# A change to a kernel

A Trainium2 kernel in raw Bass. Each change is traced through the code before it is run; then its result is given, and at the end why.

## The inputs

From the reference program:

~~~python
kernel_name = 'mk_recurrent_d2_jaxref_r8_e56ce1'
~~~

The reference program's inputs, by name, type and shape:

~~~text
L0_attn_x: float32 [4, 512, 128]
L0_attn_Wq: float32 [128, 128]
L0_attn_Wk: float32 [128, 128]
L0_attn_Wv: float32 [128, 128]
L0_attn_Wo: float32 [128, 128]
L0_attn_bo: float32 [128]
L0_attn_lambda_q1: float32 [8]
L0_attn_lambda_k1: float32 [8]
L0_attn_lambda_q2: float32 [8]
L0_attn_lambda_k2: float32 [8]
L0_attn_delta_gain: float32 [8]
L0_attn_cos_head_delta: float32 [8]
L0_attn_cos_logit_scale_raw: float32 []
L0_attn_subln_weight: float32 [16]
L0_ffn_Wqkv: float32 [384, 128]
L0_ffn_bqkv: float32 [384]
L0_ffn_Wo: float32 [128, 128]
L0_ffn_bo: float32 [128]
L0_ffn_g1: float32 [128]
L0_ffn_be1: float32 [128]
L0_ffn_g2: float32 [128]
L0_ffn_be2: float32 [128]
L0_ffn_Wg: float32 [8, 128]
L0_ffn_W1: float32 [8, 128, 512]
L0_ffn_b1: float32 [8, 512]
L0_ffn_W2: float32 [8, 512, 128]
L0_ffn_b2: float32 [8, 128]
L1_attn_in_proj_w: float32 [4, 512, 128]
L1_attn_conv_w: float32 [4, 256, 4]
L1_attn_conv_b: float32 [4, 256]
L1_attn_x_proj_w: float32 [4, 40, 256]
L1_attn_dt_proj_w: float32 [4, 256, 8]
L1_attn_dt_proj_b: float32 [4, 256]
L1_attn_A_log: float32 [4, 256, 16]
L1_attn_D: float32 [4, 256]
L1_attn_out_proj_w: float32 [4, 128, 256]
L1_ffn_router_w: float32 [8, 128]
L1_ffn_rg: float32 [8, 128, 512]
L1_ffn_ru: float32 [8, 128, 512]
L1_ffn_rd: float32 [8, 512, 128]
L1_ffn_sg: float32 [128, 1024]
L1_ffn_su: float32 [128, 1024]
L1_ffn_sd: float32 [1024, 128]
~~~

## The kernel

This version passes the check below. Parts that the changes do not touch are left out, as marked.

~~~python
import concourse.bass as bass
from concourse import mybir
from contextlib import ExitStack
fp32 = mybir.dt.float32
bf16 = mybir.dt.bfloat16
u32 = mybir.dt.uint32
ALU = mybir.AluOpType
ACT = mybir.ActivationFunctionType
AX = mybir.AxisListType
P = 128
B, N, D = 4, 512, 128
T = B * N
# ... lines 13 to 32 left out
def build_stages(nc, A, out):
    keep = ExitStack()
    with keep:
        def sb(stack, name, shape, dtype=fp32):
            return stack.enter_context(nc.sbuf_tensor(name, shape, dtype))
# ... lines 38 to 53 left out
        with keep0:
# ... lines 55 to 402 left out
            with st2:
# ... lines 404 to 438 left out
                sem = lambda name: st2.enter_context(nc.semaphore(name))
# ... lines 440 to 444 left out
                s_cst, s_ones, s_cum, s_rk, s_rows, s_zf, s_scat, s_dch = map(sem, ("consts2", "ones_ready2", "counts_ready", "ranks2", "rows_known2", "rows_cleared2", "scattered2", "vector_steps2"))
# ... lines 446 to 454 left out
                with nc.Block() as block:
# ... lines 456 to 469 left out
                    def _(sp):
# ... lines 471 to 485 left out
                        def turn(q, more):
# ... lines 487 to 506 left out
                    def _(pool):
# ... lines 508 to 535 left out
                        def turn(q, more):
                            for k in range(PER):
                                if k == 2 and more:
                                    pool.wait_ge(s_pvd, unit(q, 4))
                                    copy_v(q * 2 + 2, 0)
                                pool.wait_ge(s_dn, blk(q, k + 1))
                                gather_weights(q, q * PER + (k + AHEAD), k % 2, k + AHEAD)
                            if more:
                                pool.wait_ge(s_pvd, unit(q, 8))
                                copy_v(q * 2 + 3, 1)
# ... lines 546 to 551 left out
                    def _(pe):
# ... lines 553 to 608 left out
                        def turn(q, u):
                            pe.wait_ge(s_pvs, unit(q, u + 1))
                            for t in range(4):
                                last = nc.tensor.transpose(bank_pv[:, P * t:P * t + P], pvs[:, P * t:P * t + P], ident[:, :])
                            last.then_inc(s_pvt, 1)
# ... lines 614 to 746 left out
            with st3:
# ... lines 748 to 763 left out
                sem = lambda name: st3.enter_context(nc.semaphore(name))
# ... lines 765 to 886 left out
        with st4:
# ... lines 888 to 924 left out
            sem = lambda name: st4.enter_context(nc.semaphore(name))
# ... lines 926 to 935 left out
            with nc.Block() as block:
                @block.sync
                def _(sp):
# ... lines 939 to 961 left out
                    def turn(q, more):
                        for i in range(2):
                            if more:
                                sp.wait_ge(s_tc, at(q, 2, i + 1))
                                sp.wait_ge(s_clr, 1)
                                load_rows(q * 2 + (2 + i), i)
                            sp.wait_ge(s_ec, at(q, 2, i + 1))
                            sp.wait_ge(s_clr, 1)
                            for k in range(3):
                                n = min(P, CAP - P * k)
                                sp.dma_start(eo_dram[bass.ds((q * 2 + i) * CAP + P * k, n), :], eo[0:n, i, k, :]).then_inc(s_es[i], 16)
                            if more:
                                load_weights(q * 2 + (2 + i), i)
# ... lines 975 to 1000 left out
                def _(pe):
                    for s in (s_gu, s_od, s_tp, s_gu8, s_ed):
                        pe.sem_inc(s, LEAD)
                    mm = nc.tensor.matmul
# ... lines 1005 to 1061 left out
                def _(act):
# ... lines 1063 to 1080 left out
                    def experts(q, more):
                        for i in range(2):
# ... lines 1083 to 1094 left out
                            nc.scalar.activation(eo[0:CAP - 2 * P, i, 2, :], e_bank[0:CAP - 2 * P, 2, :], ACT.Copy).then_inc(s_ec, 1)
# ... lines 1096 to 1169 left out
        with st5:
            UN = 32
            DR, HR, MR, KR = 8, 8, 8, 4
            DIRECT = 3
            y_bank = [st5.enter_context(nc.psum_tensor(f"y_bank{i}", [P, 512], fp32)) for i in range(2)]
            dbx = [st5.enter_context(nc.psum_tensor(f"dbx{i}", [P, 512], fp32)) for i in range(3)]
            slots = st5.enter_context(nc.psum_tensor("slots", [P, 3, 512], fp32))
            slot = [slots[:, i, :] for i in range(3)]
            dt_dram = nc.dram_tensor("dt_turn", [2, 256, 512], fp32).ap()
# ... lines 1179 to 1189 left out
            dtr = sb(st5, "dtr", [P, 2, 8, 512])
            scaled = sb(st5, "scaled", [P, 2, 4, 8, 4, 32])
            Cc = sb(st5, "Cc", [P, 5, 512])
            Bb = sb(st5, "Bb", [P, 2, 512])
            BT = sb(st5, "BT", [P, 2, 4, 16])
            xc = sb(st5, "xc", [P, 2, 2, 512])
            du = sb(st5, "du", [P, 2, 2, 512])
            spread = sb(st5, "spread_sb", [P, 4, P])
            zs = sb(st5, "zs", [P, 2, 2, 512])
            dt = sb(st5, "dt", [P, 2, 512])
            duT = sb(st5, "duT", [P, 2, 4, 256])
            dbc = sb(st5, "dbc", [41, 512])
            dec = sb(st5, "decay", [P, DR, 512])
            hs = sb(st5, "hs", [P, HR, 512])
            hcm = sb(st5, "hcm", [P, MR, 512])
# ... lines 1205 to 1220 stand in the diff
            for p in range(UN):
                units.append((DIRECT, p // 4) if p % 4 == 3 else main[len(units) - p // 4])
            place = {x: p for p, x in enumerate(units)}
            order_in_main = {x: m for m, x in enumerate(main)}
            at = lambda l, n, per, k: l * (4 * per) + (per * n + k)
            by_parity = lambda l, n, per: l * (2 * per) + per * (n // 2 + 1)
            def wait(engine, semaphore, value):
                if not (isinstance(value, int) and value <= 0):
                    engine.wait_ge(semaphore, value)
            bank_of = [p % 3 for p in range(6)] + [0, 1] + [p % 3 for p in range(24)]
            freed_by = lambda p: max([q for q in range(p) if bank_of[q] == bank_of[p]] + [q - UN for q in range(UN) if bank_of[q] == bank_of[p]])
            first = lambda l, b: isinstance(l, int) and l == 0 and b == 0
# ... lines 1233 to 1241 left out
            with nc.Block() as block:
                @block.sync
                def _(sp):
                    def turn(semaphore, value):
                        if not (isinstance(value, int) and value <= 0):
                            sp.wait_ge(semaphore, value)
                            sp.sem_inc(s_turn, 1)
# ... lines 1249 to 1251 left out
                    def load_z_part(l):
                        sp.dma_start(w_in[:, 256:512], A["w_in"][bass.ds(l, 1), :, 256:512].rearrange("o p e -> p (o e)")).then_inc(s_wz, 16)
                    def load_pre(l):
                        one = lambda x: x[bass.ds(l, 1)]
                        sp.dma_start(w_xp[:, :, :], one(A["w_xp"]).rearrange("o p k e -> p (o k) e")).then_inc(s_wpre, 16)
                        sp.dma_start(w_dt[0:8, :], one(A["w_dt"]).rearrange("o p e -> p (o e)")).then_inc(s_wpre, 16)
                        sp.dma_start(w_dt[40:41, :].rearrange("o (h p) -> o h p", p=P), one(A["pre_cols"])[:, :, 2:4].rearrange("o p h -> o h p"), allow_slow_non_contiguous=True).then_inc(s_wpre, 16)
                        sp.dma_start(pre_cols[:, :], one(A["pre_cols"]).rearrange("o p e -> p (o e)")).then_inc(s_wpre, 16)
                    def load_post(l):
                        sp.dma_start(w_out[:, :, :], A["w_out"][bass.ds(l, 1)].rearrange("o p k e -> p (o k) e")).then_inc(s_wpost, 16)
                    def store_bc(l, n):
                        turn(s_dbc, at(l, n, 1, 1))
                        sp.dma_start(bc_dram[n % 2], dbc[8:40, :]).then_inc(s_bst, 16)
                        turn(s_bst, at(l, n, 16, 16))
# ... lines 1266 to 1268 left out
                    def spread_direct(l, n):
                        turn(s_hc, at(l, n - 1, UN, 0))
                        spread_rows(Bb[:, n % 2, :], n, 4 * DIRECT, s_c3[n % 2])
                        spread_rows(Cc[:, 3 + n % 2, :], n, 16 + 4 * DIRECT, s_c3[n % 2])
                    def spread_c(l, n, k):
                        turn(s_hc, at(l, n - 1, UN, weighed(k, 7)))
                        spread_rows(Cc[:, k, :], n, 16 + 4 * k, s_cb[k])
# ... lines 1276 to 1293 stand in the diff
                        if b == 0:
                            turn(s_wc, l * 4 + 4)
                            load_x_part(l + 1)
                        if b == 3:
                            turn(s_z, at(l, 3, 2, 2))
# ... lines 1299 to 1306 left out
                        if b == 0 and not first(l, b):
                            turn(s_op, at(l, 0, 1, 0))
                            load_post(l)
                        spread_c(l, b + 1, 1)
                    sp.wait_ge(s_zero, 1)
                    load_pre(0)
                    sp.dma_start(a_all[:, :, :], A["a_log"]).then_inc(s_cst, 16)
                    sp.dma_start(d_all[:, :, :], A["d_col"].rearrange("l p h -> p l h")).then_inc(s_cst, 16)
                    sp.dma_start(fold[:, :], A["fold"]).then_inc(s_cst, 16)
                    sp.dma_start(spread[:, :, :], A["spread"]).then_inc(s_cst, 16)
# ... lines 1317 to 1337 stand in the diff
                def _(pool):
                    nc.gpsimd.memset(w_dt[:, :], 0.0).then_inc(s_zero, 1)
                    def gather(t):
# ... lines 1341 to 1343 left out
                    def scale_by_b(l, n, x):
                        j, kk = x % 4, x // 4
                        if x == 0:
                            wait(pool, s_bx, at(l, n - 1, UN, last_of(2) + 1))
                            pool.wait_ge(s_bt, at(l, n, 1, 1))
                            pool.wait_ge(s_dut, at(l, n, 1, 1))
                            pool.sem_inc(s_turn, 1)
                        nc.gpsimd.tensor_scalar(scaled[:, (n + 1) % 2, kk, :, j, :], duT[:, n % 2, kk, :].rearrange("p (g c) -> p g c", c=32),
                                                BT[:, n % 2, kk, 4 + j:5 + j], 1.0, ALU.mult, ALU.mult).then_inc(s_k[1], 1)
                    def weigh(l, b, p):
                        k, g = units[p]
                        pool.wait_ge(s_sc, at(l, b, UN, p + 1))
                        if k == DIRECT:
                            wait(pool, s_fk, at(l, b, 2, g // 4))
                            if g == 0:
                                pool.wait_ge(s_c3[b % 2], by_parity(l, b, 128))
                            nc.gpsimd.tensor_tensor(hck[:, g % KR, :], hs[:, p % HR, :], Cc[:, 3 + b % 2, :], ALU.mult).then_inc(s_hc, 1)
                        else:
                            m, q = order_in_main[k, g], place[k, g - 1]
                            if m % 4 == 1:
                                wait(pool, s_fm, at(l, b, 6, m // 4 - 1))
# ... lines 1365 to 1368 left out
                    def make_tap(l, tap):
# ... lines 1370 to 1372 left out
                        nc.gpsimd.tensor_tensor(w_tap[:, tap, :], w_in[:, 0:256], conv_row[:, tap, :], ALU.mult).then_inc(s_wc, 1)
                    def step(l, b):
                        for p in range(UN):
                            if units[p][0] == DIRECT or units[p][1] % 2 == 1:
                                weigh(l, b, p)
                            if p < 4:
                                for x in range(4 * p, 4 * p + 4) if first(l, b) else (8 + 2 * p, 9 + 2 * p):
                                    scale_by_b(l, b, x)
                            if first(l, b) and p in (4, 6, 8, 10):
                                gather(12 + (p - 4) // 2)
                            if p >= 28:
                                for x in (2 * (p - 28), 2 * (p - 28) + 1):
                                    scale_by_b(l, b + 1, x)
# ... lines 1386 to 1398 stand in the diff
                def _(pe):
                    mm = nc.tensor.matmul
                    def xi(l, n, h, taps, dst=slot):
                        if taps[0] == 0:
                            if h == 1:
                                pe.wait_ge(s_wc, layer(l, n) * 4 + 4)
                                if n >= 4:
                                    pe.wait_ge(s_out, at(l, n - 4, 1, 1))
                                else:
                                    wait(pe, s_out, at(l, n, 1, 1) - 4)
                                if dst is slot:
                                    wait(pe, s_dut, at(l, n, 1, 0))
                        for d in taps:
                            last = mm(dst[h][:, d:512], w_tap[:, 3 - d, P * h:P * h + P], XT[:, n % 4, 0:512 - d], start=(d == 0), stop=(d == 3))
                        if taps[-1] == 3:
                            last.then_inc(s_xi, 1)
                    def z(l, n, h):
                        wait(pe, s_wz, layer(l, n) * 16)
                        pe.wait_ge(s_dut, at(l, n, 1, 1))
                        if h == 1:
                            wait(pe, s_out, at(l, n, 1, -1))
                        elif not first(l, n):
                            pe.wait_ge(s_xc, at(l, n + 1, 2, 2))
                        e = 256 + P * h
                        mm(slot[2 * h][:, :], w_in[:, e:e + P], XT[:, n % 4, :], start=True, stop=True).then_inc(s_z, 1)
                    def x_proj(l, n, h):
                        if h == 0:
                            if not first(l, n):
                                pe.wait_ge(s_zs, at(l, n - 1, 1, 1))
                            pe.wait_ge(s_xc, at(l, n, 2, 2))
                            pe.wait_ge(s_wpre, layer(l, n) * 64 + 64)
                        last = mm(slot[2][0:40, :], w_xp[:, h, :], xc[:, n % 2, h, :], start=(h == 0), stop=(h == 1))
                        if h == 1:
                            last.then_inc(s_xp, 1)
                    def turn_b(l, n):
                        pe.wait_ge(s_dbc, at(l, n, 1, 1))
                        for kk in range(4):
                            last = mm(slot[2][:, 40 * kk:40 * kk + 40], dbc[0:40, P * kk:P * kk + P], ident[0:40, 0:40], start=True, stop=True)
# ... lines 1437 to 1443 stand in the diff
                            pe.wait_ge(s_bt, at(l, n, 1, 1))
                            wait(pe, s_out, at(l, n - 1, 1, 0))
                        else:
                            pe.wait_ge(s_dtc, at(l, n, 1, 2))
                        pe.wait_ge(s_dun, at(l, n, 2, h + 1))
                        for kk in range(4):
                            last = nc.tensor.transpose(slot[2 * h][:, P * kk:P * kk + P], du[:, n % 2, h, P * kk:P * kk + P], ident[:, :])
                        last.then_inc(s_dup, 1)
                    def out_proj(l, b, h):
                        if h == 0:
                            if not (isinstance(l, int) and (l, b) == (3, 3)):
                                pe.wait_ge(s_bt, at(l, b, 1, 3))
                            wait(pe, s_out, at(l, b, 1, 0))
                            pe.wait_ge(s_yv, at(l, b, 2, 2))
                            pe.wait_ge(s_wpost, l * 16 + (0 if b < 0 else 16))
                        last = mm(slot[2][:, :], w_out[:, h, :], zs[:, b % 2, h, :], start=(h == 0), stop=(h == 1))
                        if h == 1:
                            last.then_inc(s_op, 1)
                    def input_of(l, b, p):
                        k, g = units[p]
                        if g == 0:
                            if k == DIRECT:
# ... lines 1466 to 1471 stand in the diff
                        else:
                            for kk in range(4):
                                last = nc.tensor.transpose(dbx[bank_of[p]][:, P * kk:P * kk + P], scaled[:, (b + k) % 2, kk, g, :, :].rearrange("p j c -> p (j c)"), ident[:, :])
                            last.then_inc(s_bx, 1)
                    def start_y(l, b, h):
                        if h == 0:
                            pe.wait_ge(s_dd, l * 2 + 2)
                        wait(pe, s_yv, at(l, b, 2, h - 1))
                        for q in range(4):
                            c = slice(32 * q, 32 * q + 32)
                            last = mm(y_bank[h][c, :], d_diag[:, h, c], xc[:, b % 2, h, :], start=True, stop=False, tile_position=(0, 32 * q), skip_group_check=True)
                        last.then_inc(s_ys, 1)
                    def fold_quad(l, b, k, h):
                        pe.wait_ge(s_hc, at(l, b, UN, weighed(k, 4 * h + 3)))
                        for q in range(4):
                            g = 4 * h + q
                            src = hck[:, g % KR, :] if k == DIRECT else hcm[:, order_in_main[k, g] % MR, :]
                            last = mm(y_bank[h][32 * q:32 * q + 32, :], fold[:, :], src, start=False, stop=((k, h) in ((DIRECT - 1, 0), (DIRECT, 1))), tile_position=(0, 32 * q), skip_group_check=True)
                        last.then_inc(s_fk if k == DIRECT else s_fm, 1)
# ... lines 1491 to 1536 stand in the diff
                    for h in range(2):
                        x_proj(0, 0, h)
                    turn_b(0, 0)
                    for h in range(2):
                        dt_proj(0, 0, h)
# ... lines 1542 to 1556 stand in the diff
                        out_proj(3, 3, h)
                @block.scalar
                def _(act):
                    def silu_xi(l, n, src=slot):
                        act.wait_ge(s_wpre, layer(l, n) * 64 + 64)
                        wait(act, s_ys, at(l, n - 1, 2, 0))
                        for h in (1, 0):
                            act.wait_ge(s_xi, at(l, n, 2, 2 - h))
                            nc.scalar.activation(xc[:, n % 2, h, :], src[h][:, :], ACT.Silu, bias=pre_cols[:, h:h + 1]).then_inc(s_xc, 1)
                    def silu_z(l, b):
                        wait(act, s_op, at(l, b, 1, -1))
                        act.wait_ge(s_z, at(l, b, 2, 2))
# ... lines 1569 to 1575 stand in the diff
                        wait(act, s_k[1], at(l, n - 1, 16, 0))
                        act.wait_ge(s_dup, at(l, n, 2, 2))
                        nc.scalar.activation(duT[:, n % 2, :, :].rearrange("p k (h c) -> p h k c", c=P), slots[:, 0:3:2, :].rearrange("p h (k c) -> p h k c", c=P), ACT.Copy).then_inc(s_dut, 1)
                    def copy_bt(l, n):
                        wait(act, s_k[1], at(l, n - 1, 16, 0))
# ... lines 1581 to 1587 stand in the diff
                        act.wait_ge(s_dun, at(l, n, 2, 2))
                        nc.scalar.activation(dt[:, :, :], slots[:, 0:2, :], ACT.Copy).then_inc(s_dtc, 1)
                    def copy_first_dt(h):
                        act.wait_ge(s_dun, h + 1)
                        nc.scalar.activation(dt[:, h, :], slot[h][:, :], ACT.Copy).then_inc(s_dtc, 1)
                    def exp_dt(l, n):
                        act.wait_ge(s_ab, at(l, n, 2, 1))
                        nc.scalar.activation(dt[:, :, :], dt[:, :, :], ACT.Exp, scale=-1.0).then_inc(s_ab, 1)
# ... lines 1596 to 1598 left out
                    def copy_out(l, b):
                        act.wait_ge(s_op, at(l, b, 1, 1))
                        nc.scalar.activation(XT[:, b % 4, :], slot[2][:, :], ACT.Copy).then_inc(s_out, 1)
                    def scale_by_b(l, n, k, x):
                        j, kk = x % 4, x // 4
                        if x == 0:
                            if k == 0:
                                wait(act, s_bx, at(l, n - 1, UN, last_of(1) + 1))
                                act.wait_ge(s_bt, at(l, n, 1, 1))
                                act.wait_ge(s_dut, at(l, n, 1, 1))
                            else:
                                act.wait_ge(s_bx, at(l, n, UN, last_of(0) + 1))
                        nc.scalar.activation(scaled[:, (n + k) % 2, kk, :, j, :], duT[:, n % 2, kk, :].rearrange("p (g c) -> p g c", c=32),
                                             ACT.Copy, scale=BT[:, n % 2, kk, 4 * k + j:4 * k + j + 1]).then_inc(s_k[k], 1)
# ... lines 1613 to 1631 stand in the diff
                        n = b + 1
                        if b == 0:
                            a_of_layer(l)
                        for w in range(UN):
                            decay(l, b, w)
                            if w == 0 and not first(l, b):
# ... lines 1638 to 1668 stand in the diff
                    copy_bt(0, 0)
                    abs_dt(0, 0)
                    exp_dt(0, 0)
                    log_dt(0, 0)
                    for h in range(2):
# ... lines 1674 to 1698 stand in the diff
                    def make_dt(l, n, h):
                        if h == 0:
                            dve.wait_ge(s_ln, at(l, n, 1, 1))
                        nc.vector.scalar_tensor_tensor(slot[h][:, :], slot[h][:, :], 0.0, dt[:, h, :], ALU.max, ALU.add).then_inc(s_dt, 1)
                    def make_du(l, n, h):
                        if h == 0:
                            wait(dve, s_bx, at(l, n - 1, UN, 0))
                        dve.wait_ge(s_dt, at(l, n, 2, h + 1))
                        dve.wait_ge(s_xc, at(l, n, 2, 2))
                        TT(du[:, n % 2, h, :], slot[h][:, :], xc[:, n % 2, h, :], ALU.mult).then_inc(s_dun, 1)
# ... lines 1709 to 1714 left out
                    def mix(b):
                        dve.wait_ge(s_gath[b], 16 * 2 * 4)
                        for i in range(2):
                            for t in range(4):
                                row = GATE[:, 4 * b + t, :]
                                last = nc.vector.scalar_tensor_tensor(row, back[:, b, i, t, :], share[:, i, 4 * b + t:4 * b + t + 1], row, ALU.mult, ALU.add)
                            last.then_inc(s_fin, 1)
                            dve.wait_ge(s_fin, 2 * b + i + 1)
                    def times_b(l, b, g):
                        p = place[DIRECT, g]
                        if g == 0:
                            dve.wait_ge(s_c3[b % 2], by_parity(l, b, 128))
                        dve.wait_ge(s_bx, at(l, b, UN, p + 1))
                        TT(dbx[bank_of[p]][:, :], dbx[bank_of[p]][:, :], Bb[:, b % 2, :], ALU.mult).then_inc(s_mul, 1)
                    def scan(l, b, p):
                        k, g = units[p]
                        dve.wait_ge(s_dec, at(l, b, UN, p + 1))
                        if k == DIRECT:
# ... lines 1733 to 1735 left out
                        wait(dve, s_hc, at(l, b, UN, hc_after[p - HR] if p >= HR else hc_after[p - HR + UN] - UN))
                        nc.vector.tensor_tensor_scan(hs[:, p % HR, :], dec[:, p % DR, :], dbx[bank_of[p]][:, :], 0.0, ALU.mult, ALU.add).then_inc(s_sc, 1)
                    def step(l, b):
                        n = b + 1
                        for u in range(UN):
# ... lines 1741 to 1766 stand in the diff
                        gate_y(3, 3, h)
        st6 = ExitStack()
        with st6:
            X = sb(st6, "X6", [P, NT, D])
            bank = [st6.enter_context(nc.psum_tensor(f"s6_bank{i}", [P, 4, D], fp32)) for i in range(4)]
            sem = lambda name: st6.enter_context(nc.semaphore(name))
            s_g6 = sem("gate_ready")
            s_t6, s_r6, s_o6 = map(sem, ("s_by_token", "x_steps", "x_transfers"))
# ... lines 1775 to 1802 left out
def laid_out(i):
# ... lines 1804 to 1810 left out
    spread = np.stack([(np.arange(128)[:, None] == 32 * j + part[None] % 32) for j in range(4)], 1).astype(np.float32)
    a = {
# ... lines 1813 to 1832 left out
        "spread": spread, "fold": np.tile(np.eye(32, dtype=np.float32), (4, 1)),
# ... lines 1834 to 1850 left out
~~~

## The check

Each version is built for the chip and then run in the instruction-level simulator with its race detector on. The run must end, and the outputs must be finite and agree with the reference within bounds. A version can fail by a data race, a semaphore race, a deadlock, NaN or inf, wrong values, a read of memory that it has not written, or a refusal by the build. The simulator fills memory that was never written with NaN and refuses most reads of bytes that still belong to an earlier tile.

## Change 1, to the kernel above

~~~diff
--- before.py
+++ after.py
@@ -1205,16 +1205,16 @@
             hck = sb(st5, "hck", [P, KR, 512])
             back = dtr[:, 1, :, :].rearrange("p (b i) (t d) -> p b i t d", i=2, d=D)
             sem = lambda name: st5.enter_context(nc.semaphore(name))
-            s_cst, s_wpre, s_wpost, s_wz, s_zero, s_neg = map(sem, ("consts5", "pre_weights", "post_weights", "z_weights", "w_dt_cleared", "a_steps"))
+            s_cst, s_wpre, s_wpost, s_wz, s_zero = map(sem, ("consts5", "pre_weights", "post_weights", "z_weights", "w_dt_cleared"))
             s_xi, s_z, s_xp, s_btp, s_dtp, s_dup, s_op = map(sem, ("xi_in_psum", "z_in_psum", "xproj_in_psum", "bT_in_psum", "dt_in_psum", "duT_in_psum", "out_in_psum"))
             s_xc, s_zs, s_dbc, s_dut, s_bt, s_ab, s_ln, s_out = map(sem, ("xc_ready", "zs_ready", "dbc_ready", "duT_ready", "bT_ready", "abs_and_exp_ready", "softplus_log", "x_of_layer"))
-            s_ac, s_dd = map(sem, ("a_and_d_of_layer", "d_diag_ready"))
+            s_ac, s_dd = map(sem, ("a_negated_and_of_layer", "d_diag_ready"))
             s_dt, s_dtc, s_dun, s_yv = map(sem, ("dt_in_psum_ready", "dt_copied", "du_ready", "yv_ready"))
             s_k = [sem(f"scaled_by_b{k}") for k in range(3)]
             s_bx, s_mul, s_dec, s_sc, s_hc, s_ys, s_fm, s_fk = map(sem, ("dbx_in_psum", "dbx_times_b", "decay_ready", "scan_done", "hc_ready", "y_started", "hcm_folded", "hck_folded"))
             s_bst, s_dst, s_cb, s_c3 = sem("bc_stored"), sem("dt_stored"), [sem(f"c_spread{k}") for k in range(3)], [sem(f"b3_c3_spread{i}") for i in range(2)]
             s_dtr = [sem(f"dt_spread{i}") for i in range(2)]
-            s_gz, s_fin, s_turn, s_one = map(sem, ("rows_cleared5", "mixture_steps", "turns_taken", "ones_row"))
+            s_gz, s_fin, s_turn, s_dsp, s_dcp = map(sem, ("ones_and_rows_cleared", "mixture_steps", "turns_taken", "first_dt_spread", "first_dtr_ready"))
             s_gath = [sem(f"rows_back{b}") for b in range(B)]
             main = [(k, g) for k in range(DIRECT) for g in range(8)]
             units = []
@@ -1276,18 +1276,12 @@
                     def spread_dt(l, n):
                         turn(s_dtc, at(l, n, 1, 2))
                         sp.dma_start(dt_dram[n % 2].rearrange("(h p) t -> p h t", p=P), dt[:, :, :]).then_inc(s_dst, 16)
-                        turn(s_dst, at(l, n, 16, 32))
+                        turn(s_dst, at(l, n, 16, 0))
                         turn(s_dec, at(l, n - 1, UN, 0))
                         if first(l, n - 1):
                             turn(s_fin, 8)
                         for j in range(4):
                             sp.dma_start(dtr[32 * j:32 * j + 32, n % 2, :, :], dt_dram[n % 2].rearrange("(g c) t -> c g t", c=32)).then_inc(s_dtr[n % 2], 16)
-                    def spread_first_dt(h):
-                        turn(s_dtc, h + 1)
-                        sp.dma_start(dt_dram[0, P * h:P * h + P, :], dt[:, h, :]).then_inc(s_dst, 16)
-                        turn(s_dst, 16 * h + 16)
-                        for j in range(4):
-                            sp.dma_start(dtr[32 * j:32 * j + 32, 0, 4 * h:4 * h + 4, :], dt_dram[0, P * h:P * h + P, :].rearrange("(g c) t -> c g t", c=32)).then_inc(s_dtr[h], 16)
                     def step(l, b):
                         if not first(l, b):
                             spread_c(l, b, 2)
@@ -1317,21 +1311,19 @@
                     load_post(0)
                     store_bc(0, 0)
                     spread_direct(0, 0)
-                    for h in range(2):
-                        spread_first_dt(h)
                     for k in range(DIRECT):
                         spread_c(0, 0, k)
                     for b in range(4):
                         step(0, b)
-                    with sp.Fori(1, 4) as l:
+                    for l in range(1, 4):
                         for b in range(4):
                             step(l, b)
                     sp.wait_ge(s_cb[0], 64 * 17)
                     sp.wait_ge(s_cb[1], 64 * 17)
                     sp.wait_ge(s_cb[2], 64 * 16)
                     sp.wait_ge(s_c3[0], 128 * 9)
-                    sp.wait_ge(s_dtr[0], 64 * 9)
-                    sp.wait_ge(s_dtr[1], 64 * 9)
+                    sp.wait_ge(s_dtr[0], 64 * 8)
+                    sp.wait_ge(s_dtr[1], 64 * 8)
                     sp.wait_ge(s_wz, 16 * 4)
                     sp.wait_ge(s_wpre, 64 * 5)
                 @block.gpsimd
@@ -1386,13 +1378,19 @@
                             if b == 2 and p in (6, 8, 10, 12):
                                 make_tap(l, (p - 6) // 2)
                     for b in range(3):
-                        pool.wait_ge(s_gz, b + 1)
+                        pool.wait_ge(s_gz, b + 2)
                         for t in range(4 * b, 4 * b + 4):
                             gather(t)
-                    pool.wait_ge(s_gz, 4)
+                        if b == 1:
+                            pool.wait_ge(s_bt, 1)
+                            pool.wait_ge(s_dut, 1)
+                            for x in range(10, 16):
+                                nc.gpsimd.tensor_scalar(scaled[:, 0, x // 4, :, x % 4, :], duT[:, 0, x // 4, :].rearrange("p (g c) -> p g c", c=32),
+                                                        BT[:, 0, x // 4, x % 4:x % 4 + 1], 1.0, ALU.mult, ALU.mult).then_inc(s_k[0], 1)
+                    pool.wait_ge(s_gz, 5)
                     for b in range(4):
                         step(0, b)
-                    with pool.Fori(1, 4) as l:
+                    for l in range(1, 4):
                         for b in range(4):
                             step(l, b)
                 @block.tensor
@@ -1437,7 +1435,7 @@
                         last.then_inc(s_btp, 1)
                     def dt_proj(l, n, h):
                         pe.wait_ge(s_dbc, at(l, n, 1, 1))
-                        pe.wait_ge(s_one, 1)
+                        pe.wait_ge(s_gz, 1)
                         mm(slot[h][:, :], w_dt[:, P * h:P * h + P], dbc[:, :], start=True, stop=True).then_inc(s_dtp, 1)
                     def turn_du(l, n, h):
                         if h == 1:
@@ -1466,6 +1464,8 @@
                                 pe.wait_ge(s_dun, at(l, b, 2, 2))
                             else:
                                 pe.wait_ge(s_k[k], at(l, b, 16, 16))
+                        if first(l, b) and p == 0:
+                            pe.wait_ge(s_dcp, 8)
                         wait(pe, s_sc, at(l, b, UN, freed_by(p) + 1))
                         if k == DIRECT:
                             mm(dbx[bank_of[p]][:, :], spread[:, g % 4, :], du[:, b % 2, g // 4, :], start=True, stop=True).then_inc(s_bx, 1)
@@ -1491,46 +1491,44 @@
                     def step(l, b):
                         n = b + 1
                         for v in range(UN):
-                            input_of(l, b, v)
                             if v == 0 and not first(l, b):
                                 z(l, b, 0)
-                            if v in (3, 4):
-                                x_proj(l, n, v - 3)
-                            if v == 6:
+                            input_of(l, b, v)
+                            if v in (1, 2):
+                                x_proj(l, n, v - 1)
+                            if v == 4:
                                 turn_b(l, n)
-                            if v in (7, 8):
-                                dt_proj(l, n, v - 7)
+                            if v in (5, 6):
+                                dt_proj(l, n, v - 5)
                             if not first(l, b):
-                                if v == 5:
+                                if v == 0:
+                                    fold_quad(l, b - 1, 2, 0)
+                                if v == 7:
                                     fold_quad(l, b - 1, 2, 1)
-                                if v == 6:
+                                if v == 8:
                                     fold_quad(l, b - 1, DIRECT, 1)
-                                if v in (13, 14):
-                                    out_proj(l, b - 1, v - 13)
-                            if v in (10, 11):
-                                start_y(l, b, v - 10)
-                            if v == 12:
+                                if v in (14, 15):
+                                    out_proj(l, b - 1, v - 14)
+                            if v in (10, 12):
+                                start_y(l, b, (v - 10) // 2)
+                            if v == 13:
                                 fold_quad(l, b, 0, 0)
-                            if v in (15, 16):
-                                turn_du(l, n, v - 15)
-                            if v == 17:
+                            if v == 16:
                                 fold_quad(l, b, 0, 1)
+                            if v in (17, 18):
+                                turn_du(l, n, v - 17)
+                            if v == 19:
+                                fold_quad(l, b, DIRECT, 0)
                             if v == 20:
-                                fold_quad(l, b, DIRECT, 0)
-                            if v == 21:
                                 fold_quad(l, b, 1, 0)
-                            if v in (18, 19, 22, 23):
-                                tap = (18, 19, 22, 23).index(v)
-                                xi(l, b + 2, 1, (tap,))
-                            if v in (24, 25, 28, 29):
-                                tap = (24, 25, 28, 29).index(v)
-                                xi(l, b + 2, 0, (tap,))
-                            if v == 27:
+                            if v in (21, 22, 23, 24):
+                                xi(l, b + 2, 1, (v - 21,))
+                            if v in (25, 27, 28, 29):
+                                xi(l, b + 2, 0, ((25, 27, 28, 29).index(v),))
+                            if v == 26:
                                 fold_quad(l, b, 1, 1)
                             if v == 30:
                                 z(l, n, 1)
-                            if v == 31:
-                                fold_quad(l, b, 2, 0)
                     every = (0, 1, 2, 3)
                     for h in (1, 0):
                         xi(0, 0, h, every)
@@ -1542,15 +1540,20 @@
                     xi(0, 1, 1, every, y_bank)
                     for h in range(2):
                         turn_du(0, 0, h)
+                    pe.wait_ge(s_cst, 64)
+                    for g in range(8):
+                        pe.wait_ge(s_dtc, g // 4 + 1)
+                        wait(pe, s_dcp, g - 2)
+                        mm(dbx[g % 3][:, :], spread[:, g % 4, :], dt[:, g // 4, :], start=True, stop=True).then_inc(s_dsp, 1)
                     xi(0, 1, 0, every, y_bank)
                     for h in (1, 0):
                         z(0, 0, h)
-                    pe.wait_ge(s_cst, 64)
                     for b in range(4):
                         step(0, b)
-                    with pe.Fori(1, 4) as l:
+                    for l in range(1, 4):
                         for b in range(4):
                             step(l, b)
+                    fold_quad(3, 3, 2, 0)
                     fold_quad(3, 3, 2, 1)
                     fold_quad(3, 3, DIRECT, 1)
                     for h in range(2):
@@ -1569,7 +1572,7 @@
                         nc.scalar.activation(zs[:, b % 2, :, :], slots[:, 0:3:2, :], ACT.Silu).then_inc(s_zs, 1)
                     def copy_dbc(l, n):
                         wait(act, s_bst, at(l, n, 16, 0))
-                        act.wait_ge(s_one, 1)
+                        act.wait_ge(s_gz, 1)
                         act.wait_ge(s_xp, at(l, n, 1, 1))
                         nc.scalar.activation(dbc[0:40, :], slot[2][0:40, :], ACT.Copy).then_inc(s_dbc, 1)
                     def copy_dut(l, n):
@@ -1581,7 +1584,7 @@
                         act.wait_ge(s_btp, at(l, n, 1, 1))
                         nc.scalar.activation(BT[:, n % 2, :, :], slot[2][:, 0:160].rearrange("p (k c) -> p k c", c=40)[:, :, 8:24], ACT.Copy).then_inc(s_bt, 1)
                     def abs_dt(l, n):
-                        wait(act, s_dst, at(l, n, 16, 16) if not first(l, n) else 0)
+                        wait(act, s_dst, at(l, n - 1, 16, 0))
                         act.wait_ge(s_dtp, at(l, n, 2, 2))
                         nc.scalar.activation(dt[:, :, :], slots[:, 0:2, :], ACT.Abs).then_inc(s_ab, 1)
                     def copy_dt(l, n):
@@ -1613,19 +1616,19 @@
                     def d_of_layer(l):
                         wait(act, s_ys, at(l, 0, 2, 0))
                         nc.scalar.activation(d_cur[:, :], d_all[:, bass.ds(l, 1), :].rearrange("p l h -> p (l h)"), ACT.Copy).then_inc(s_ac, 1)
-                        act.wait_ge(s_ac, l * 2 + 2)
+                        act.wait_ge(s_ac, l * 2 + 4)
                         for h in range(2):
                             nc.scalar.activation(d_diag[:, h, :], ident[:, :], ACT.Copy, scale=d_cur[:, h:h + 1]).then_inc(s_dd, 1)
                     def a_of_layer(l):
                         wait(act, s_dec, at(l, 0, UN, 0))
                         nc.scalar.activation(a_cur[:, :], a_all[:, bass.ds(l, 1), :].rearrange("p l u -> p (l u)"), ACT.Copy).then_inc(s_ac, 1)
-                        act.wait_ge(s_ac, l * 2 + 1)
+                        act.wait_ge(s_ac, l * 2 + 3)
                     def decay(l, b, p):
                         k, g = units[p]
-                        if p == 0:
-                            act.wait_ge(s_dtr[b % 2], by_parity(l, b, 64) + 64 * (b % 2))
-                        if first(l, b) and (k, g) == (0, 4):
-                            act.wait_ge(s_dtr[1], 64)
+                        if first(l, b):
+                            act.wait_ge(s_dcp, g + 1)
+                        elif p == 0:
+                            act.wait_ge(s_dtr[b % 2], by_parity(l, b, 64) - 64 * (1 - b % 2))
                         wait(act, s_sc, at(l, b, UN, p - DR + 1))
                         nc.scalar.activation(dec[:, p % DR, :], dtr[:, b % 2, g, :], ACT.Exp, scale=a_cur[:, 4 * g + k:4 * g + k + 1]).then_inc(s_dec, 1)
                     def step(l, b):
@@ -1638,31 +1641,31 @@
                                 silu_xi(l, n)
                                 silu_z(l, b)
                                 act.preload_act_table_set("natural_log_exp_and_others")
-                            if b == 0 and w == 3:
+                            if b == 0 and w == 6:
                                 d_of_layer(l)
+                            if w == 3:
+                                copy_dbc(l, n)
                             if w == 5:
-                                copy_dbc(l, n)
+                                copy_bt(l, n)
                             if w == 8:
-                                copy_bt(l, n)
-                            if w == 11:
                                 abs_dt(l, n)
-                            if w == 12:
+                            if w == 9:
                                 exp_dt(l, n)
-                            if w == 13:
+                            if w == 10:
                                 log_dt(l, n)
-                            if w == 17:
+                            if w == 15:
                                 copy_dt(l, n)
-                            if w == 19:
+                            if w == 18 and not first(l, b):
+                                copy_out(l, b - 1)
+                            if w == 21:
                                 copy_dut(l, n)
                             if w in last_scales:
                                 for x in last_scales[w]:
                                     scale_by_b(l, b, 2, x)
-                            if w == 16 and not first(l, b):
-                                copy_out(l, b - 1)
                             if 22 <= w < 30:
                                 for x in (2 * (w - 22), 2 * (w - 22) + 1):
                                     scale_by_b(l, n, 0, x)
-                    last_scales = {14: (0, 1, 2), 15: (3, 4, 5), 16: (6, 7), 17: (8, 9), 18: (10, 11), 19: (12, 13), 21: (14, 15)}
+                    last_scales = {12: (0, 1), 13: (2, 3), 14: (4, 5), 16: (6, 7), 17: (8, 9), 19: (10, 11, 12), 20: (13, 14, 15)}
                     silu_xi(0, 0)
                     act.preload_act_table_set("natural_log_exp_and_others")
                     copy_dbc(0, 0)
@@ -1674,25 +1677,25 @@
                         copy_first_dt(h)
                     act.wait_ge(s_cst, 64)
                     flat = a_all[:, :, :].rearrange("p l u -> p (l u)")
-                    nc.scalar.activation(flat, flat, ACT.Exp).then_inc(s_neg, 1)
-                    act.wait_ge(s_neg, 1)
-                    nc.scalar.activation(flat, flat, ACT.Copy, scale=-1.0).then_inc(s_neg, 1)
-                    act.wait_ge(s_neg, 2)
+                    nc.scalar.activation(flat, flat, ACT.Exp).then_inc(s_ac, 1)
+                    act.wait_ge(s_ac, 1)
+                    nc.scalar.activation(flat, flat, ACT.Copy, scale=-1.0).then_inc(s_ac, 1)
+                    act.wait_ge(s_ac, 2)
                     copy_dut(0, 0)
-                    for x in range(8):
+                    for x in range(10):
                         scale_by_b(0, 0, 0, x)
                     silu_xi(0, 1, y_bank)
                     silu_z(0, 0)
                     act.preload_act_table_set("natural_log_exp_and_others")
                     for b in range(4):
                         step(0, b)
-                    with act.Fori(1, 4) as l:
+                    for l in range(1, 4):
                         for b in range(4):
                             step(l, b)
                     copy_out(3, 3)
                 @block.vector
                 def _(dve):
-                    nc.vector.memset(dbc[32:41, :], 1.0).then_inc(s_one, 1)
+                    nc.vector.memset(dbc[32:41, :], 1.0).then_inc(s_gz, 1)
                     for b in range(B):
                         nc.vector.memset(back[:, b, :, :, :], 0.0).then_inc(s_gz, 1)
                     TT = nc.vector.tensor_tensor
@@ -1741,26 +1744,25 @@
                             if u % 4 == 3:
                                 times_b(l, b, u // 4)
                             scan(l, b, u)
-                            if u == 7 and not first(l, b):
+                            if u == 8 and not first(l, b):
                                 for h in range(2):
                                     gate_y(l, b - 1, h)
-                            if u in (11, 12):
-                                make_dt(l, n, u - 11)
-                                make_du(l, n, u - 11)
+                            if u in (9, 10):
+                                make_dt(l, n, u - 9)
+                                make_du(l, n, u - 9)
                             if first(l, b) and u in (4, 15):
                                 mix(2 if u == 4 else 3)
-                    mix(0)
                     for h in range(2):
                         make_dt(0, 0, h)
                         make_du(0, 0, h)
-                    mix(1)
-                    dve.wait_ge(s_dut, 1)
-                    for x in range(8, 16):
-                        nc.vector.tensor_scalar(scaled[:, 0, x // 4, :, x % 4, :], duT[:, 0, x // 4, :].rearrange("p (g c) -> p g c", c=32),
-                                                BT[:, 0, x // 4, x % 4:x % 4 + 1], 1.0, ALU.mult, ALU.mult).then_inc(s_k[0], 1)
+                    for g in range(8):
+                        dve.wait_ge(s_dsp, g + 1)
+                        nc.vector.tensor_copy(dtr[:, 0, g, :], dbx[g % 3][:, :]).then_inc(s_dcp, 1)
+                    for b in range(2):
+                        mix(b)
                     for b in range(4):
                         step(0, b)
-                    with dve.Fori(1, 4) as l:
+                    for l in range(1, 4):
                         for b in range(4):
                             step(l, b)
                     for h in range(2):
~~~

### Trace

1. Hunks in order.
- Semaphores: `s_neg` and `s_one` go; `s_dsp` and `s_dcp` come. The `s_ac` and `s_gz` names change.
- SP: `spread_first_dt` is gone. The `s_dst` wait and the `s_dtr` closing waits are lower.
- All engines: `Fori(1, 4)` becomes `range(1, 4)`.
- Pool: `s_gz` waits go up by one. Pool computes x 10..15 of `scaled[:, 0]` and increments `s_k[0]`.
- PE: eight `spread` matmuls go into `dbx[g % 3]`, `input_of` gains `s_dcp >= 8`, and z, folds, x_proj, dt_proj, turn_du and xi move.
- ACT: `s_dst`, `s_ac` and `s_dtr` counts change, step positions and `last_scales` move, and the prologue scales 10 x.
- DVE: eight copies `dbx -> dtr[:, 0]` are added, the mixes move later, and gate_y/make_dt move to u = 8 and 9, 10.

2. `s_gz` and `s_ac`. DVE increments `s_gz` once for the `dbc` ones and then four times for `back`. Pool waits 2, 3, 4, 5, and PE and ACT wait 1. Only DVE increments, in queue order, so each count names one memset. `s_ac` starts at 2 after Exp and Copy. `a_of_layer(0)` makes 3 (waits 3) and `d_of_layer(0)` makes 4 (waits 4). Layer 3 gives 9 and 10 against 3*2+3 and 3*2+4. All match.

3. First dt without DRAM. `dt[:, h, :]` comes from `copy_first_dt`, and PE waits `s_dtc >= g // 4 + 1`. `spread` comes under `s_cst >= 64`. The operator is one where the row equals 32*(g%4) + part%32. Row 32j+c of `dtr[:, 0, g]` should hold dt row 32g+c, which is half g//4, row 32*(g%4)+c. The line defining `part` is left out, but DIRECT units pair the same `spread` on `du` with this `dtr`, so the channel per partition agrees.

4. Bank reuse: matmul g=3 reuses `dbx[0]` and waits `s_dcp >= 1`, which is copy 0. g=7 waits 5, which is copy 4, the earlier user of bank 1. `input_of(0,0,0)` waits 8 before the first transpose. The copy reads PSUM fp32 and writes SBUF fp32, which is legal for DVE. `back` is `dtr[:, 1]`, so it is disjoint. `first` decays wait `g + 1`, the copy that wrote that row.

5. Does `abs_dt(0,1)` overwrite `dt` under the spread matmuls? Its `s_dst` value is 0 and so skipped. It waits `s_dtp >= 4`, from dt_proj issued after PE passed `s_dcp >= 8`, which implies all eight matmuls. Closed.

6. DMA counts. `spread_dt(0,1)` is the first store: `s_dst` = 16 and the wait is 16. `abs_dt` for n=2 waits 16, the store of n=1. `s_dtr[1]` gets 64 for n=1, and decay b=1 waits 64-0. Decay b=2 waits 128-64 = 64, which is n=2. n = 1..16 gives eight each, matching the closing 64*8. The overwrite of `dtr[:, 0]` at n=2 waits `s_dec >= 32`, all of b=0.

7. `s_k[0]` from two engines: ACT adds 10 and Pool 6, and PE waits 16. Can later ACT increments stand in for Pool's? ACT's next come at w=22 of step(0,0), where x=0 waits for `s_bx` past `last_of(1)`; PE cannot post that before 16 is met. Closed. Pool waits `s_bt` and `s_dut` before reading. Overwrites of `BT[:, 0]` and `duT[:, 0]` for n=2 wait `s_k[1] >= 16`, later in Pool's own queue, and PE's `s_k[0]` wait also lies behind the progress that leads there. Could Pool's wait hang? `s_dut` needs turn_du, which needs make_du, now first on DVE and free of gathers. The gathers for mix(0) and mix(1) are issued before Pool waits.

8. PE fold order. Quads go (0,0) v13, (0,1) v16, (1,0) v20, (1,1) v26, (2,0) next v0, (2,1) next v7. DIRECT goes at 19 and next v8. `s_fm` still counts quads in order. The last (2,0) is added after the loop. Stop flags stay last: (2,0) ends y_bank[0] and (DIRECT,1) ends y_bank[1].

9. Hang by late folds? Pool at p=1 waits `s_fm >= 6b-1`, which is (2,0) at v0. That needs products of (2,3) from the previous step, already ahead in Pool's queue. Pool at p=3 waits `s_fk >= 2b`, from v8. PE at v8 needs `freed_by(8)` = 6, so scan 6. Scan 6 needs unit 30's product of the previous step, already made. So v8 is reached, Pool releases, x 14 and 15 of k=1 finish, and (1,0) at v10 gets `s_k[1]`. Scan 10 needs unit 2, weighed with its pair at p=4. No cycle. m=9, 13, 17, 21 sit at p = 12, 17, 22, 28 and need folds at v13, 16, 20, 26. Those inputs need scans 10, 13, 17, 23 and products from p ≤ 4, 9, 14, 20. All precede.

10. z before input at v0: z(l,b,0) waits `s_xc` for b+1, from silu_xi at ACT w=0. That needs decay(b,0), whose `s_sc` value is the earlier scan 24. It does not need input_of(b,0). silu_z then follows z. No cycle.

11. Slots. x_proj at v1 waits `s_zs`, so slot[2] and slot[0] are read out. turn_b and dt_proj wait `s_dbc`. out_proj at v14 waits copy_bt(b+1) by `at(l,b-1,1,3)`. turn_du h=0 waits copy_dt (n=1: 3), and h=1 waits `s_out` 4l+b, ACT's copy_out at w=18. xi at v21 waits copy_dut at w=21, whose decay needs only scan 13 and whose input needs v18. z h=1 at v30 waits `s_dut` and `s_out`. Each write follows its last reader.

12. ACT and DVE positions. ACT w=3 needs v2, w=5 needs v4, w=8 needs v6 (freed by scan 3). DVE u=8 gate needs folds at v7 and v8, both reachable. DVE u=9 waits log_dt at w=10, and decay(10) needs `s_sc` 3. copy_dt w=15 needs u=10. `last_scales` totals 2+2+2+2+2+3+3 = 16. x=0 at w=12 waits `s_bx` 10, PE v9. (2,0) sits at p=21, after ACT w=20. start_y at v10 waits `s_yv` and `s_dd`, the latter from w=6, after silu_xi(0,1,y_bank) read y_bank. Closed.

13. Unrolled loop. `first` needs l==0, and the `(3, 3)` test in out_proj meets only the tail call. `load_x_part(l + 1)` becomes static index 4 at l=3. The array depth is left out, but the rolled loop addressed the same layer and `s_wpre` counts to 64*5. Whether omitted lines use `s_one` cannot be seen.

14. Weighing. The riskiest new access is the overwrite of `dt` by `abs_dt(0,1)` while PE spreads it. It is closed by `s_dtp` behind `s_dcp >= 8`. Next is the reuse of `dbx`, closed by `wait(pe, s_dcp, g - 2)`. Counts agree and no cycle appears, so the forecast is a pass, with remaining risk in the omitted lines.

Verdict before the run: it passes the check (chance of passing: 82 in 100).

### Result

The version passed the check. It also gave the right result on a Trainium2 chip.

## Why change 1 passed

A near version deadlocked:

~~~text
DeadlockException: Deadlock detected!
simulate(): machine quiescent with 41 timeline(s) still parked — deadlock:
  core 0 I-10430: parked on SemWait { wait: SyncWait { sync_type: semaphore, id: 210, ant_name: Some("xc_ready"), wait_mode: sem_ge_imm, wait_value: Some(36), wait_reg: None }, receive_overhead_ns: 29 }
  core 0 I-12651: parked on SemWait { wait: SyncWait { sync_type: semaphore, id: 209, ant_name: Some("out_in_psum"), wait_mode: sem_ge_imm, wait_value: Some(16), wait_reg: None }, receive_overhead_ns: 8 }
[cut]
~~~

From that version to this one (the hunks that bear on the fault; 10 others are left out):

~~~diff
--- before.py
+++ after.py
@@ -1492,4 +1492,6 @@
                         n = b + 1
                         for v in range(UN):
+                            if v == 0 and not first(l, b):
+                                z(l, b, 0)
                             input_of(l, b, v)
                             if v in (1, 2):
@@ -1526,6 +1528,6 @@
                             if v == 26:
                                 fold_quad(l, b, 1, 1)
-                            if v in (30, 31):
-                                z(l, n, 31 - v)
+                            if v == 30:
+                                z(l, n, 1)
                     every = (0, 1, 2, 3)
                     for h in (1, 0):
~~~

The easiest place to break is the last trip of `z(..., 0)`. For h = 0 it runs `pe.wait_ge(s_xc, at(l, n + 1, 2, 2))`, so it needs the `silu_xi` of one step further on. This version issues it as `z(l, b, 0)` under `if v == 0 and not first(l, b)`. The largest call is `z(3, 3, 0)`, which waits for 34. `silu_xi` runs for n = 0 to 16, two increments each, which makes 34.

The near version used `if v in (30, 31): z(l, n, 31 - v)`. At v = 31 of `step(3, 3)` that is `z(3, 4, 0)`, which waits for 2 * 17 + 2 = 36. No `silu_xi` for that count exists. The message shows `xc_ready` with `wait_value: Some(36)`.

The closing `out_proj(3, 3, h)` stands later in the PE stream, so `s_op` never reaches 16. The second parked wait, `out_in_psum` at 16, is likely `copy_out(3, 3)`.

The rule comes from the code and the message: a wait must not exceed all the increments the program makes. The h = 1 call left at v = 30 needs `s_dut` 17 and `s_out` 15, and both are reached. The `s_one` and `s_neg` merges are unrelated to the hang.

The trace in hindsight. The forecast was right. Step 10 came nearest: it showed that `z(l, b, 0)` at v = 0 needs only `silu_xi` at w = 0, behind the earlier scan 24. It did not run the last trip, where 34 increments meet a wait for 34, so the margin that the near version lost went unexamined. Step 14 named the `dt` overwrite as the riskiest access instead. That access is indeed closed, but it is not where the near version failed.



Step 3 rested on the left-out `part`, and step 13 on the left-out array depth. Step 12 used the left-out `last_of`. The result settles these doubts for this version, including the static layer index and any hidden use of `s_one`.

To carry over. When a call with a look-ahead wait moves between the end of one step and the start of the next, compute its wait value on the last trip and compare it with the total increments the program ever makes.
